# A change to a kernel

A Trainium2 kernel in raw Bass. Each change is traced through the code before it is run; then its result is given, and at the end why.

## The inputs

From the reference program:

~~~python
kernel_name = 'mk_prb_d1_jaxref_r8_66ae17'
_drawn_inputs = setup_inputs
def setup_inputs(seed: int=0):
    np.random.seed(seed)
    _w = jnp.asarray
    def _L0_attn_setup():
        import jax, jax.numpy as jnp
        import numpy as np
        HIDDEN = 256
        HEADS = 16
        HEAD_DIM = HIDDEN // HEADS
        NEG = -10000000000.0
        key = jax.random.key(seed)
        k1, k2, k3 = jax.random.split(key, 3)
        x = jax.random.normal(k1, (2, 256, HIDDEN), dtype=jnp.float32)
        w_qkv = jax.random.normal(k2, (HIDDEN, 3 * HIDDEN), dtype=jnp.float32) / np.sqrt(HIDDEN)
        w_out = jax.random.normal(k3, (HIDDEN, HIDDEN), dtype=jnp.float32) / np.sqrt(HIDDEN)
        return {'x': x, 'w_qkv': w_qkv, 'w_out': w_out}
    _L0_attn_in = _L0_attn_setup()
    def _L0_ffn_setup():
        import jax, jax.numpy as jnp
        import numpy as np
        BF16 = jnp.bfloat16
        E4M3 = jnp.float8_e4m3fn
        FEATURES = 256
        HIDDEN = 1024
        B, S = (4, 256)
        def _qdot(x, w, out_dtype=BF16):
            return jnp.dot(x.astype(E4M3), w.astype(E4M3), preferred_element_type=out_dtype)
        key = jax.random.key(seed)
        k1, k2, k3 = jax.random.split(key, 3)
        x = jax.random.normal(k1, (B, S, FEATURES), dtype=BF16)
        w_gating = jax.random.normal(k2, (2, FEATURES, HIDDEN), dtype=jnp.float32) / np.sqrt(FEATURES)
        w_linear = jax.random.normal(k3, (HIDDEN, FEATURES), dtype=jnp.float32) / np.sqrt(HIDDEN)
        return {'x': x, 'w_gating': w_gating, 'w_linear': w_linear}
    _L0_ffn_in = _L0_ffn_setup()
    _d = {'L0_attn_x': _L0_attn_in['x'], 'L0_attn_w_qkv': _L0_attn_in['w_qkv'], 'L0_attn_w_out': _L0_attn_in['w_out'], 'L0_ffn_w_gating': _L0_ffn_in['w_gating'], 'L0_ffn_w_linear': _L0_ffn_in['w_linear']}
    _x0 = _d['L0_attn_x']
    _d['L0_attn_x'] = jax.random.normal(jax.random.fold_in(jax.random.key(seed), 1), (16, 256, 256), dtype=_x0.dtype)
    del _x0
    return _d
def setup_inputs(seed=0):
    import zlib
    import numpy as np
    out = dict(_drawn_inputs(seed))
    spreads = {}
    factors = {}
    for name, (base, spread) in spreads.items():
        noise = np.random.default_rng([zlib.crc32(name.encode()), seed]).standard_normal(out[name].shape)
        drawn = base * np.exp(spread * noise) if base else spread * noise
        out[name] = jnp.asarray(drawn.astype(out[name].dtype))
    for name, factor in factors.items():
        out[name] = (out[name] * factor).astype(out[name].dtype)
    return out
~~~

## The kernel

This version passes the check below. Parts that the changes do not touch are left out, as marked.

~~~python
from contextlib import ExitStack
import concourse.bass as bass
from concourse import mybir
F32 = mybir.dt.float32
F32R = mybir.dt.float32r
BF16 = mybir.dt.bfloat16
FP8 = mybir.dt.float8e4
ALU = mybir.AluOpType
ACT = mybir.ActivationFunctionType
AXIS_X = mybir.AxisListType.X
P = 128
EPS = 1e-5
MASKED = -1e30
def attention_ffn(nc, x, w_qkv, w_out, w_gating, w_linear, out):
    B, S, D = x.shape
    H = 16
    DH = D // H
    HID = w_linear.shape[0]
    KD = D // P
    TILES = B * S // P
    CT = 4
    C = CT * P
    CHUNKS = TILES // CT
    J = HID // P
    QT = S // P
    HG = 4
    G = H // HG
    PAIRS = H // 2
    UNITS = 6
    NB = 4
    ROW = P // 2 - 1
    WARM_UP = 30
    Q_SCALE = DH ** -0.5
    QLO, QHI, KHI, KLO = range(4)
    x_tiles = x.rearrange("b (t p) d -> p (b t) d", p=P)
    out_tiles = out.rearrange("b (t p) d -> b p t d", p=P)
    xt_store = nc.dram_tensor("xt_store", (B, P, 2 * KD, S), F32, kind="Internal").ap()
    ctx = ExitStack()
    with ctx:
        def sb(name, shape, dt):
            return ctx.enter_context(nc.sbuf_tensor(name, shape, dt))
        def sem(name):
            return ctx.enter_context(nc.semaphore(name))
        xres = sb("xres", [P, TILES, D], F32)
        stack = [sb(f"stack{i}", [P, PAIRS, 2, S], F32R) for i in range(NB)]
        arena = sb("arena", [P, UNITS, 2, 512], F32)
        wg_raw = arena[:, :, :, :].rearrange("p n e b -> p (n e b)")[:, 0:2 * KD * HID].rearrange("p (g k n) -> p g k n", g=2, k=KD)
        wl_raw = arena[:, :, :, :].rearrange("p n e b -> p (n e b)")[:, 2 * KD * HID:2 * KD * HID + J * D].rearrange("p (j n) -> p j n", j=J)
        w_raw = sb("w_raw", [P, KD, 4 * D], F32)
        wq_part = sb("wq_part", [P, 2, KD, 4 * D], F32R)
        wg8 = sb("wg8", [P, 2, KD, HID], FP8)
        wl8 = sb("wl8", [P, J, D], FP8)
        xn = sb("xn", [P, CT, D], F32)
        xt_part = sb("xt_part", [P, 2, KD, C], F32R)
        x8 = sb("x8", [P, KD, C], FP8)
        gate = sb("gate", [P, 2, C], BF16)
        act8 = sb("act8", [P, J, C], FP8)
        ffn = sb("ffn", [P, 2, 2, D], BF16)
        stats = sb("stats", [P, CT, 6], F32)
        mean_var = sb("mean_var", [P, CT, 2], F32)
        var_eps = sb("var_eps", [P, CT], F32)
        rstd = sb("rstd", [P, CT], F32)
        minus_half = sb("minus_half", [P, CT], F32)
        ident = sb("ident", [P, P], F32)
        zeros = sb("zeros", [2 * DH, S], F32)
        causal = sb("causal", [P, QT, P], BF16)
        masked = sb("masked", [P, 3, 512], BF16)
        xs = [sb(f"xs{i}", [P, 2, KD, S], F32R) for i in range(2)]
        qk_part = sb("qk_part", [P, 2, 4, S], F32R)
        v_aug = [sb(f"v_aug{i}", [P, QT, H, 2 * DH], F32) for i in range(3)]
        row_max = sb("row_max", [P, 2, QT, H], F32)
        neg_max = sb("neg_max", [H, S], F32R)
        o_raw = w_raw[:, 1, :].rearrange("p (g s) -> p g s", g=G)
        y = [w_raw[:, 0, i * QT * D:(i + 1) * QT * D].rearrange("p (t d) -> p t d", t=QT) for i in range(2)]
        r_den = sb("r_den", [P, QT, H], F32)
        o_norm = xn[:, 0:QT, :]
        ot_part = xt_part[:, :, :, 0:S]
        ps = ctx.enter_context(nc.psum_tensor("ps", [P, 8, 512], F32))
        gate_ps, up_ps, xt_ps = [ps[:, i, :] for i in (0, 1)], [ps[:, i, :] for i in (2, 3)], [ps[:, i, :] for i in (4, 5)]
        max_ps, exp_ps, pv_ps, misc = ps[:, 0:3, :], ps[:, 3:5, :], ps[:, 5, :], ps[:, 6:8, :]
        down_ps = [misc[:, 0, :], misc[:, 1, :]]
        x0_in = [sem(f"x0_in{i}") for i in range(2)]
        x_in = [sem(f"x_in{i}") for i in range(3)]
        wg_in = [sem(f"wg_in{i}") for i in range(2)]
        wl_in, wq_in = sem("wl_in"), sem("wq_in")
        wg_cast = sem("wg_cast")
        wl_cast, wq_scaled, wq_hi_done, wq_split = sem("wl_cast"), sem("wq_scaled"), sem("wq_hi_done"), sem("wq_split")
        const_step, consts = sem("const_step"), sem("consts")
        stats_step, stats_done, eps_added, rstd_done, xn_done = sem("stats_step"), sem("stats_done"), sem("eps_added"), sem("rstd_done"), sem("xn_done")
        xt_ready, xt_hi, x8_done, xt_lo, xt_stored = sem("xt_ready"), sem("xt_hi"), sem("x8_done"), sem("xt_lo"), sem("xt_stored")
        gate_ready, up_ready, gelu_done, act_done = sem("gate_ready"), sem("up_ready"), sem("gelu_done"), sem("act_done")
        down_ready, ffn_done, residual_done = sem("down_ready"), sem("ffn_done"), sem("residual_done")
        xs_in = [sem(f"xs_in{i}") for i in range(2)]
        qk_ready = [sem(f"qk_ready{i}") for i in range(2)]
        qk_hi = [sem(f"qk_hi{i}") for i in range(2)]
        qk_lo = [sem(f"qk_lo{i}") for i in range(2)]
        v_ones, stack_zero, stack_ones = sem("v_ones"), sem("stack_zero"), sem("stack_ones")
        v_ready, v_done = sem("v_ready"), sem("v_done")
        stacked = [sem(f"stacked{i}") for i in range(2)]
        max_ready, max_done = sem("max_ready"), sem("max_done")
        maxt_ready, neg_done, neg_in = sem("maxt_ready"), sem("neg_done"), sem("neg_in")
        exp_ready, exp_done, p_masked = sem("exp_ready"), sem("exp_done"), sem("p_masked")
        pv_ready, o_raw_done = sem("pv_ready"), sem("o_raw_done")
        o_ready, den_done, o_norm_done = sem("o_ready"), sem("den_done"), sem("o_norm_done")
        ot_ready, ot_hi, ot_lo = sem("ot_ready"), sem("ot_hi"), sem("ot_lo")
        y_ready, y_done = sem("y_ready"), sem("y_done")
        y_stored = [sem(f"y_stored{i}") for i in range(2)]
        block = ctx.enter_context(nc.Block())
        def ffn_steps(step, project):
            for c in range(CHUNKS):
                step(c, c < CHUNKS - 1, c < CHUNKS - 2)
                if c >= CHUNKS - 3 and c < CHUNKS - 1:
                    project(c - CHUNKS + 3)
        def at(c, n):
            return isinstance(c, int) and c == n
        def by_head(w, which):
            return w.rearrange("p (g j u d) -> p g u d j", g=2, u=2, d=DH) if which < 2 else w
        def by_row(w, which):
            return w.rearrange("p (g u d j) -> p g u d j", g=2, u=2, d=DH) if which < 2 else w
        def settled(eng):
            eng.nop(nofuse=True)
        def has(b):
            return 0 <= b < B
        @block.sync
        def _(sp):
            def load_x(c, n, done):
                sp.dma_start(xres[:, c * CT:(c + n) * CT, :], x_tiles[:, c * CT:(c + n) * CT, :]).then_inc(done, 16)
            for i in range(2):
                half = slice(i * CT // 2, (i + 1) * CT // 2)
                sp.dma_start(xres[:, half, :], x_tiles[:, half, :]).then_inc(x0_in[i], 16)
            for i in range(2):
                sp.dma_start(wg_raw[:, i], w_gating[i].rearrange("(k p) n -> p k n", p=P)).then_inc(wg_in[i], 16)
            load_x(1, 1, x_in[0])
            sp.dma_start(wl_raw, w_linear.rearrange("(j p) n -> p j n", p=P)).then_inc(wl_in, 16)
            load_x(2, 1, x_in[1])
            def store_xt(c):
                sp.wait_ge(xt_lo, KD * (c + 1))
                for i in range(C // S):
                    sp.dma_start(xt_store[bass.ds(c * (C // S) + i, 1)].rearrange("b p k s -> (b p) k s"),
                                 xt_part[:, :, :, i * S:(i + 1) * S].rearrange("p a k s -> p (a k) s").bitcast(F32)
                                 ).then_inc(xt_stored, 16)
            store_xt(0)
            load_x(3, CHUNKS - 3, x_in[2])
            sp.dma_start(w_raw[:, :, 0:3 * D], w_qkv.rearrange("(k p) n -> p k n", p=P)).then_inc(wq_in, 16)
            sp.dma_start(w_raw[:, :, 3 * D:4 * D], w_out.rearrange("(k p) n -> p k n", p=P)).then_inc(wq_in, 16)
            sp.wait_ge(v_ones, 4)
            for i in range(NB):
                sp.dma_start(stack[i][3:P:4, :, :, :].rearrange("p j a s -> p (j a) s").bitcast(F32),
                             zeros[:, :].unsqueeze(1).broadcast_to([2 * DH, 2 * PAIRS, S])).then_inc(stack_zero, 16)
            store_xt(1)
            sp.wait_ge(stack_zero, 16 * NB)
            for i in range(NB):
                sp.dma_start(stack[i][ROW:P:64, :, 1, :].bitcast(F32),
                             v_aug[0][0:2, 0, 0:PAIRS, :].rearrange("p h e -> p (h e)").unsqueeze(1).broadcast_to([2, PAIRS, S])
                             ).then_inc(stack_ones, 16)
            for c in range(2, CHUNKS - 3):
                store_xt(c)
            def load_xs(b):
                if b >= 2:
                    sp.wait_ge(v_ready, b - 1)
                if b == 2:
                    sp.wait_ge(xt_stored, 16 * (B - 4))
                if b == 3:
                    sp.wait_ge(xt_stored, 16 * B)
                sp.dma_start(xs[b % 2][:, :, :, :].rearrange("p a k s -> p (a k) s").bitcast(F32),
                             xt_store[b]).then_inc(xs_in[b % 2], 16)
            def fill_stack(b, g):
                sp.wait_ge(qk_lo[g], b + 1)
                if b >= NB:
                    sp.wait_ge(exp_ready, UNITS * (b - NB) + 3 * (g + 1))
                half = slice(4 * g, 4 * g + 4)
                for slot, parts in enumerate((slice(QHI, KLO), slice(QHI, KLO + 1, 2), slice(QLO, KLO, 2))):
                    sp.dma_start(stack[b % NB][slot:P:4, half, :, :].bitcast(F32),
                                 qk_part[:, g, parts, :].bitcast(F32)).then_inc(stacked[g], 16)
            def place_max(b):
                sp.wait_ge(neg_done, b + 1)
                sp.dma_start(stack[b % NB][ROW:P:64, :, 0, :].bitcast(F32), neg_max[:, :].bitcast(F32)).then_inc(neg_in, 16)
            def store_y(b):
                sp.wait_ge(y_done, b + 1)
                sp.dma_start(out_tiles[b], y[b % 2][:, :, :]).then_inc(y_stored[b % 2], 16)
            sp.wait_ge(xt_stored, 16 * (B - 6))
            load_xs(0)
            load_xs(1)
# ... lines 184 to 187 left out
            load_xs(2)
            sp.wait_ge(stack_ones, 16 * NB)
            for g in range(2):
                fill_stack(1, g)
            store_xt(CHUNKS - 1)
            for s in range(B + 4):
                if has(s - 1):
                    place_max(s - 1)
                if s >= 1 and has(s + 1):
                    fill_stack(s + 1, 1)
                if has(s - 3):
# ... lines 199 to 203 left out
            for i in range(2):
                sp.wait_ge(y_stored[i], 16 * (B // 2))
        @block.gpsimd
        def _(pool):
            chain = [0]
            def link(ins):
                chain[0] += 1
                ins.then_inc(const_step, 1)
                pool.wait_ge(const_step, chain[0])
            nc.gpsimd.memset(minus_half[:], -0.5)
            nc.gpsimd.memset(ident[:], 0.0)
            link(nc.gpsimd.memset(causal[:], 0.0))
            link(nc.gpsimd.affine_select(ident[:], ident[:], pattern=[[1, P]], compare_op=ALU.not_equal, fill=1.0,
                                         base=0, channel_multiplier=-1))
            nc.gpsimd.affine_select(causal[:, 1, :], causal[:, 1, :], pattern=[[-1, P]], compare_op=ALU.is_ge,
                                    fill=MASKED, base=0, channel_multiplier=1).then_inc(consts, 1)
            def find_rstd(c):
                pool.wait_ge(stats_done, c + 1)
                settled(pool)
                nc.gpsimd.tensor_scalar(var_eps[:], mean_var[:, :, 1], EPS, None, ALU.add).then_inc(eps_added, 1)
                pool.wait_ge(eps_added, c + 1)
                nc.gpsimd.tensor_tensor(rstd[:], var_eps[:], minus_half[:], ALU.pow).then_inc(rstd_done, 1)
            find_rstd(0)
            find_rstd(1)
            def step(c, has_next, has_stats):
                if has_stats:
                    find_rstd(c + 2)
                for i in range(2):
                    pool.wait_ge(ffn_done, 2 * c + i + 1)
                    t = c * CT + 2 * i
                    nc.gpsimd.tensor_tensor(xres[:, bass.ds(t, 2), :], xres[:, bass.ds(t, 2), :], ffn[:, i],
                                            ALU.add).then_inc(residual_done, 1)
                if at(c, 0):
                    pool.wait_ge(wq_in, 32)
                    nc.gpsimd.tensor_scalar(w_raw[:, :, 0:D], w_raw[:, :, 0:D], Q_SCALE, None, ALU.mult).then_inc(wq_scaled, 1)
            ffn_steps(step, lambda b: None)
            def mask(b, n):
                pool.wait_ge(exp_done, UNITS * b + n + 1)
                width = P if n % 3 == 0 else 2 * P
                diag = arena[:, n, :, :].rearrange("p e (h q) -> p (e h) q", q=width)[:, :, 0:P]
                nc.gpsimd.affine_select(diag, diag, pattern=[[0, 1024 // width], [1, P]], compare_op=ALU.is_ge, fill=0.0,
                                        base=0, channel_multiplier=-1).then_inc(p_masked, 1)
            for b in range(B):
                for n in range(UNITS):
                    mask(b, n)
        @block.vector
        def _(dve):
            def tile(c, i):
                return xres[:, bass.ds(c * CT + i, 1), :].rearrange("p a d -> p (a d)")
            def find_stats(c, i):
                if at(c, 0) and i % 2 == 0:
                    dve.wait_ge(x0_in[i // 2], 16)
                elif i == 0 and isinstance(c, int):
                    dve.wait_ge(x_in[min(c, 3) - 1], 16)
                if i == 0 and not isinstance(c, int):
                    dve.wait_ge(x_in[2], 16)
                ins = nc.vector.bn_stats(stats[:, i, :], tile(c, i))
                if i == CT - 1:
                    ins.then_inc(stats_step, 1)
            def aggregate(c):
                dve.wait_ge(stats_step, c + 1)
                settled(dve)
                for i in range(CT):
                    last = nc.vector.bn_aggr(mean_var[:, i, :], stats[:, i, :])
                last.then_inc(stats_done, 1)
            def normalize(c, i):
                if i == 0:
                    dve.wait_ge(rstd_done, c + 1)
                    if not at(c, 0):
                        dve.wait_ge(xt_ready, KD * c)
                ins = nc.vector.tensor_scalar(xn[:, i, :], tile(c, i), mean_var[:, i, 0:1], rstd[:, i:i + 1],
                                              ALU.subtract, ALU.mult)
                if i == CT - 1:
                    ins.then_inc(xn_done, 1)
            def split_xt(c):
                for k in range(KD):
                    dve.wait_ge(xt_hi, KD * c + k + 1)
                    nc.vector.tensor_tensor(xt_part[:, 1, k, :], xt_ps[k][:], xt_part[:, 0, k, :].bitcast(F32),
                                            ALU.subtract).then_inc(xt_lo, 1)
            for i in range(3):
                nc.vector.memset(v_aug[i][:, :, :, :], 1.0).then_inc(v_ones, 1)
            nc.vector.memset(zeros[:, :], 0.0).then_inc(v_ones, 1)
            for i in range(CT):
                find_stats(0, i)
            aggregate(0)
            for i in range(CT):
                normalize(0, i)
            dve.wait_ge(wg_in[1], 16)
            nc.vector.tensor_copy(wg8[:, 1], wg_raw[:, 1], saturate=False).then_inc(wg_cast, 1)
            for i in range(CT):
                find_stats(1, i)
            aggregate(1)
            split_xt(0)
            def step(c, has_next, has_stats):
                for j in range(J):
                    dve.wait_ge(gelu_done, J * c + j + 1)
                    dve.wait_ge(up_ready, J * c + j + 1)
                    settled(dve)
                    nc.vector.tensor_tensor(act8[:, j, :], up_ps[j % 2][:], gate[:, j % 2, :], ALU.mult, saturate=False).then_inc(act_done, 1)
                    if has_next and j < CT:
                        normalize(c + 1, j)
                    if has_stats and j >= CT:
                        find_stats(c + 2, j - CT)
                    if 1 <= c <= 4 and j == 6:
                        cols = slice((c - 1) * D, c * D)
                        dve.wait_ge(wq_hi_done, c)
                        for k in range(KD):
                            last = nc.vector.tensor_tensor(by_row(wq_part[:, 1, k, cols], c - 1), by_head(w_raw[:, k, cols], c - 1),
                                                           by_row(wq_part[:, 0, k, cols].bitcast(F32), c - 1), ALU.subtract)
                        last.then_inc(wq_split, 1)
                if has_next:
                    split_xt(c + 1)
                if has_stats:
                    aggregate(c + 2)
            def split_qk(b, u):
                dve.wait_ge(qk_hi[u], b + 1)
                nc.vector.tensor_tensor(qk_part[:, u, QLO:KLO + 1:3, :], misc[:, 1 - u, :].rearrange("p (a s) -> p a s", a=2),
                                        qk_part[:, u, QHI:KLO, :].bitcast(F32), ALU.subtract).then_inc(qk_lo[u], 1)
            def first_batches(b):
                for g in range(2):
                    split_qk(b, g)
            ffn_steps(step, first_batches)
            def find_max(b, n):
                dve.wait_ge(max_ready, UNITS * b + n + 1)
                heads, qt = (4, 0) if n % 3 == 0 else (2, 1)
                width = 512 // heads
                j0 = n // 3 * 4 + (n % 3 - 1) * 2 if qt else n // 3 * 4
                for u in range(2):
                    place = (2 * (UNITS * b + n) + u) % 3
                    for i in range(heads):
                        col = PAIRS * u + j0 + i
                        last = nc.vector.tensor_tensor_reduce(
                            masked[:, place, i * width:(i + 1) * width], max_ps[:, place, i * width:(i + 1) * width],
                            causal[:, 1 - qt:2, :].rearrange("p a k -> p (a k)"), 1.0, -3e38,
                            ALU.add, ALU.max, row_max[:, b % 2, qt, col:col + 1])
                    last.then_inc(max_done, 1)
            def negate_max(b):
                dve.wait_ge(maxt_ready, b + 1)
                if b >= 1:
                    dve.wait_ge(neg_in, 16 * b)
                nc.vector.tensor_scalar(neg_max[:, :], misc[0:H, 0, 0:S], -1.0, None, ALU.mult).then_inc(neg_done, 1)
            def normalize_o(b):
                o_ps = misc[:, :, :].rearrange("p t (h e) -> p t h e", h=H)
                dve.wait_ge(o_ready, b + 1)
                nc.vector.reciprocal(r_den[:], o_ps[:, :, :, DH]).then_inc(den_done, 1)
                dve.wait_ge(den_done, b + 1)
                nc.vector.tensor_tensor(o_norm[:, :, :].rearrange("p t (h d) -> p (t h) d", h=H),
                                        misc[:, :, :].rearrange("p t (h e) -> p (t h) e", h=H)[:, :, 0:DH],
                                        r_den[:, :, :].rearrange("p t h -> p (t h)").unsqueeze(2).broadcast_to([P, QT * H, DH]),
                                        ALU.mult).then_inc(o_norm_done, 1)
            def split_ot(b):
                dve.wait_ge(ot_hi, b + 1)
                nc.vector.tensor_tensor(ot_part[:, 1], misc[:, 1, :].rearrange("p (c s) -> p c s", c=KD),
                                        ot_part[:, 0].bitcast(F32), ALU.subtract).then_inc(ot_lo, 1)
            def add_y(b):
                dve.wait_ge(y_ready, b + 1)
                if b >= 2:
                    dve.wait_ge(y_stored[b % 2], 16 * (b // 2))
                nc.vector.tensor_tensor(y[b % 2][:, :, :], misc[:, 1, :].rearrange("p (t d) -> p t d", t=QT),
                                        xres[:, b * QT:(b + 1) * QT, :], ALU.add).then_inc(y_done, 1)
            for s in range(B + 4):
                if has(s - 3):
# ... lines 366 to 382 left out
                if has(s - 2):
                    normalize_o(s - 2)
                if has(s):
                    find_max(s, 4)
        @block.scalar
        def _(act):
            act.wait_ge(wg_in[0], 16)
            nc.scalar.copy(wg8[:, 0], wg_raw[:, 0], saturate=False).then_inc(wg_cast, 1)
            def evacuate_xt(c):
                for k in range(KD):
                    act.wait_ge(xt_ready, KD * c + k + 1)
                    settled(act)
                    nc.scalar.copy(x8[:, k, :], xt_ps[k][:], saturate=False).then_inc(x8_done, 1)
                    if k == 0 and not (isinstance(c, int) and c == 0):
                        act.wait_ge(xt_stored, 16 * (C // S) * c)
                    nc.scalar.copy(xt_part[:, 0, k, :], xt_ps[k][:]).then_inc(xt_hi, 1)
            evacuate_xt(0)
            def step(c, has_next, has_stats):
                for j in range(J):
                    act.wait_ge(gate_ready, J * c + j + 1)
                    if j >= 2:
                        act.wait_ge(act_done, J * c + j - 1)
                    nc.scalar.activation(gate[:, j % 2, :], gate_ps[j % 2][:], ACT.Gelu_apprx_tanh).then_inc(gelu_done, 1)
                    if at(c, 0) and j >= J // 2:
                        rows = slice(2 * j - J, 2 * j - J + 2)
                        act.wait_ge(wl_in, 16)
                        nc.scalar.copy(wl8[:, rows, :], wl_raw[:, rows, :], saturate=False).then_inc(wl_cast, 1)
                    if 1 <= c <= 4 and j == 4:
                        if c == 1:
                            act.wait_ge(wq_scaled, 1)
                        cols = slice((c - 1) * D, c * D)
                        for k in range(KD):
                            last = nc.scalar.copy(by_row(wq_part[:, 0, k, cols], c - 1), by_head(w_raw[:, k, cols], c - 1))
                        last.then_inc(wq_hi_done, 1)
                if has_next:
                    evacuate_xt(c + 1)
                for i in range(2):
                    act.wait_ge(down_ready, 2 * c + i + 1)
                    if not (isinstance(c, int) and c == 0):
                        act.wait_ge(residual_done, 2 * c + i - 1)
                    nc.scalar.copy(ffn[:, i], down_ps[i].rearrange("p (t d) -> p t d", t=2)).then_inc(ffn_done, 1)
            def evacuate_qk(b, u):
                act.wait_ge(qk_ready[u], b + 1)
                if b >= 1:
                    act.wait_ge(stacked[u], 48 * b)
                nc.scalar.copy(qk_part[:, u, QHI:KLO, :], misc[:, 1 - u, :].rearrange("p (a s) -> p a s", a=2)).then_inc(qk_hi[u], 1)
            def evacuate_v(b):
                act.wait_ge(v_ready, b + 1)
                if b < 3:
                    act.wait_ge(v_ones, 3)
                else:
                    act.wait_ge(pv_ready, 2 * (b - 2))
                nc.scalar.copy(v_aug[b % 3][:, :, :, 0:DH], misc[:, 0, :].rearrange("p (t h d) -> p t h d", t=QT, h=H)).then_inc(v_done, 1)
            def save_o(b, u):
                act.wait_ge(pv_ready, 2 * b + u + 1)
                if b >= 1:
                    act.wait_ge(o_ready, b)
                nc.scalar.copy(o_raw[:, 2 * u:2 * u + 2, :], pv_ps.rearrange("p (g s) -> p g s", g=2)).then_inc(o_raw_done, 1)
            def exponent(b, n):
                act.wait_ge(exp_ready, UNITS * b + n + 1)
                if b >= 1 and n % 3 == 0:
                    act.wait_ge(pv_ready, 2 * (b - 1) + n // 3 + 1)
                nc.scalar.activation(arena[:, n, :, :], exp_ps, ACT.Exp).then_inc(exp_done, 1)
            def round_ot(b):
                act.wait_ge(ot_ready, b + 1)
                if b == 0:
                    act.wait_ge(xt_stored, 16 * B)
                nc.scalar.copy(ot_part[:, 0], misc[:, 1, :].rearrange("p (c s) -> p c s", c=KD)).then_inc(ot_hi, 1)
            def first_batches(b):
                for g in range(2):
                    evacuate_qk(b, g)
                if b == 0:
                    evacuate_v(0)
# ... lines 456 to 476 left out
                    exponent(s - 1, 2)
        @block.tensor
        def _(pe):
            def transpose_x(c):
                pe.wait_ge(xn_done, c + 1)
                for k in range(KD):
                    if not (isinstance(c, int) and c == 0):
                        pe.wait_ge(xt_lo, KD * (c - 1) + k + 1)
                    for i in range(CT):
                        last = nc.tensor.transpose(xt_ps[k][:, i * P:(i + 1) * P], xn[:, i, k * P:(k + 1) * P], ident[:])
                    last.then_inc(xt_ready, 1)
            pe.wait_ge(consts, 1)
            for i in range(WARM_UP):
                nc.tensor.transpose(gate_ps[0][:, 0:P], ident[:], ident[:])
            transpose_x(0)
            pe.wait_ge(wg_cast, 2)
            def step(c, has_next, has_stats):
                started = not (isinstance(c, int) and c == 0)
                pe.wait_ge(x8_done, KD * (c + 1))
                for j in range(J):
                    if started or j >= 2:
                        pe.wait_ge(gelu_done, J * c + j - 1)
                        settled(pe)
                    for k in range(KD):
                        last = nc.tensor.matmul(gate_ps[j % 2][:], wg8[:, 0, k, j * P:(j + 1) * P], x8[:, k, :],
                                                start=(k == 0), stop=(k == KD - 1))
                    last.then_inc(gate_ready, 1)
                    if started or j >= 2:
                        pe.wait_ge(act_done, J * c + j - 1)
                        settled(pe)
                    for k in range(KD):
                        last = nc.tensor.matmul(up_ps[j % 2][:], wg8[:, 1, k, j * P:(j + 1) * P], x8[:, k, :],
                                                start=(k == 0), stop=(k == KD - 1))
                    last.then_inc(up_ready, 1)
                if has_next:
                    transpose_x(c + 1)
                if not started:
                    pe.wait_ge(wl_cast, J // 2)
                for i in range(2):
                    if c >= CHUNKS - 2:
                        pe.wait_ge(*((v_done, 1) if i == 0 and c == CHUNKS - 2 else (qk_lo[1 - i], c - CHUNKS + 3)))
                    elif started:
                        pe.wait_ge(ffn_done, 2 * (c - 1) + i + 1)
                        settled(pe)
                    for t in range(2):
                        for j in range(J):
                            tok = (2 * i + t) * P
                            if i == t == 0 and j in (0, J - 1):
                                pe.wait_ge(act_done, J * c + (J - 1 if j == 0 else J))
                                settled(pe)
                            last = nc.tensor.matmul(down_ps[i][:, t * D:(t + 1) * D], act8[:, j, tok:tok + P], wl8[:, j, :],
                                                    start=(j == 0), stop=(j == J - 1))
                    last.then_inc(down_ready, 1)
            TERMS = [(a, z, kt) for a, z in ((0, 0), (0, 1), (1, 0)) for kt in range(KD)]
            def project_qk(b, u):
                if u == 0:
                    pe.wait_ge(xs_in[b % 2], 16 * (b // 2 + 1))
                for s in range(2):
                    col = s * D + u * P
                    for i, (a, z, kt) in enumerate(TERMS):
                        last = nc.tensor.matmul(misc[:, 1 - u, s * S:(s + 1) * S], wq_part[:, a, kt, col:col + P],
                                                xs[b % 2][:, z, kt, :], start=(i == 0), stop=(i == len(TERMS) - 1))
                last.then_inc(qk_ready[u], 1)
            def project_v(b):
                for t in range(QT):
                    for i, (a, z, kt) in enumerate(TERMS):
                        last = nc.tensor.matmul(misc[:, 0, t * D:(t + 1) * D], xs[b % 2][:, z, kt, t * P:(t + 1) * P],
                                                wq_part[:, a, kt, 2 * D:3 * D], start=(i == 0), stop=(i == len(TERMS) - 1))
                last.then_inc(v_ready, 1)
            def first_batches(b):
                if b == 0:
                    pe.wait_ge(wq_split, 4)
                for g in range(2):
                    pe.wait_ge(ffn_done, 2 * (CHUNKS - 2 + b) - g)
                    project_qk(b, g)
                if b == 0:
                    pe.wait_ge(qk_lo[1], 1)
                    project_v(0)
# ... lines 555 to 610 left out
            def transpose_max(b):
                pe.wait_ge(max_done, 2 * UNITS * (b + 1))
                for t in range(QT):
                    last = nc.tensor.transpose(misc[0:H, 0, t * P:(t + 1) * P], row_max[:, b % 2, t, :], ident[:])
                last.then_inc(maxt_ready, 1)
            def transpose_o(b):
                pe.wait_ge(o_raw_done, 2 * (b + 1))
                for t in range(QT):
                    for g in range(G):
                        last = nc.tensor.transpose(misc[:, t, g * P:(g + 1) * P], o_raw[:, g, t * P:(t + 1) * P], ident[:])
                last.then_inc(o_ready, 1)
            def transpose_back(b):
                pe.wait_ge(o_norm_done, b + 1)
                for c in range(KD):
                    for t in range(QT):
                        last = nc.tensor.transpose(misc[:, 1, c * S + t * P:c * S + (t + 1) * P],
                                                   o_norm[:, t, c * P:(c + 1) * P], ident[:])
                last.then_inc(ot_ready, 1)
            def project_out(b):
                pe.wait_ge(ot_lo, b + 1)
                for t in range(QT):
                    for i, (a, z, c) in enumerate(TERMS):
                        last = nc.tensor.matmul(misc[:, 1, t * D:(t + 1) * D], ot_part[:, z, c, t * P:(t + 1) * P],
                                                wq_part[:, a, c, 3 * D:4 * D], start=(i == 0), stop=(i == len(TERMS) - 1))
                last.then_inc(y_ready, 1)
            pe.wait_ge(act_done, J * CHUNKS)
            for s in range(B + 4):
                if has(s - 1):
# ... lines 639 to 661 left out
                if has(s + 2):
                    pe.wait_ge(*((y_done, s - 2) if s >= 3 else (qk_lo[0], s + 2) if s >= 1 else (ffn_done, 2 * CHUNKS)))
                    project_qk(s + 2, 0)
                if has(s - 2):
# ... lines 666 to 668 left out
                if has(s + 1):
                    pe.wait_ge(*((neg_done, s) if s >= 1 else (ffn_done, 2 * CHUNKS - 1)))
                    project_v(s + 1)
                if has(s):
# ... lines 673 to 691 left out
_INS = ["L0_attn_x", "L0_attn_w_qkv", "L0_attn_w_out", "L0_ffn_w_gating", "L0_ffn_w_linear"]
_OUTS = [((16, 256, 256), "float32")]
def kernel(**inputs):
# ... lines 695 to 700 left out
    for name in _INS:
        a = _np.ascontiguousarray(inputs[name])
        arrays[f"in_{name}_dram"] = a
        args.append(nc.dram_tensor(f"in_{name}_dram", a.shape, _mybir.dt.from_np(a.dtype), kind="ExternalInput").ap())
    for i, (shape, dtype) in enumerate(_OUTS):
        dt = _mybir.dt.from_np(_np.dtype(dtype))
        args.append(nc.dram_tensor(f"out_{i}_dram", shape, dt, kind="ExternalOutput").ap())
# ... lines 708 to 712 left out
~~~

## The check

Each version is built for the chip and then run in the instruction-level simulator with its race detector on. The run must end, and the outputs must be finite and agree with the reference within bounds. A version can fail by a data race, a semaphore race, a deadlock, NaN or inf, wrong values, a read of memory that it has not written, or a refusal by the build. The simulator fills memory that was never written with NaN and refuses most reads of bytes that still belong to an earlier tile.

## Change 1, to the kernel above

~~~diff
--- before.py
+++ after.py
@@ -58,9 +58,7 @@
         ffn = sb("ffn", [P, 2, 2, D], BF16)
         stats = sb("stats", [P, CT, 6], F32)
         mean_var = sb("mean_var", [P, CT, 2], F32)
-        var_eps = sb("var_eps", [P, CT], F32)
         rstd = sb("rstd", [P, CT], F32)
-        minus_half = sb("minus_half", [P, CT], F32)
         ident = sb("ident", [P, P], F32)
         zeros = sb("zeros", [2 * DH, S], F32)
         causal = sb("causal", [P, QT, P], BF16)
@@ -80,13 +78,13 @@
         max_ps, exp_ps, pv_ps, misc = ps[:, 0:3, :], ps[:, 3:5, :], ps[:, 5, :], ps[:, 6:8, :]
         down_ps = [misc[:, 0, :], misc[:, 1, :]]
         x0_in = [sem(f"x0_in{i}") for i in range(2)]
-        x_in = [sem(f"x_in{i}") for i in range(3)]
+        x_in = [sem(f"x_in{i}") for i in range(CHUNKS - 1)]
         wg_in = [sem(f"wg_in{i}") for i in range(2)]
         wl_in, wq_in = sem("wl_in"), sem("wq_in")
-        wg_cast = sem("wg_cast")
+        wg_cast = [sem(f"wg_cast{i}") for i in range(2)]
         wl_cast, wq_scaled, wq_hi_done, wq_split = sem("wl_cast"), sem("wq_scaled"), sem("wq_hi_done"), sem("wq_split")
         const_step, consts = sem("const_step"), sem("consts")
-        stats_step, stats_done, eps_added, rstd_done, xn_done = sem("stats_step"), sem("stats_done"), sem("eps_added"), sem("rstd_done"), sem("xn_done")
+        stats_step, stats_done, rstd_done, xn_done = sem("stats_step"), sem("stats_done"), sem("rstd_done"), sem("xn_done")
         xt_ready, xt_hi, x8_done, xt_lo, xt_stored = sem("xt_ready"), sem("xt_hi"), sem("x8_done"), sem("xt_lo"), sem("xt_stored")
         gate_ready, up_ready, gelu_done, act_done = sem("gate_ready"), sem("up_ready"), sem("gelu_done"), sem("act_done")
         down_ready, ffn_done, residual_done = sem("down_ready"), sem("ffn_done"), sem("residual_done")
@@ -128,11 +126,16 @@
             for i in range(2):
                 half = slice(i * CT // 2, (i + 1) * CT // 2)
                 sp.dma_start(xres[:, half, :], x_tiles[:, half, :]).then_inc(x0_in[i], 16)
-            for i in range(2):
-                sp.dma_start(wg_raw[:, i], w_gating[i].rearrange("(k p) n -> p k n", p=P)).then_inc(wg_in[i], 16)
+            def load_wg(i):
+                half = slice(i * HID // 2, (i + 1) * HID // 2)
+                sp.dma_start(wg_raw[:, :, :, half].rearrange("p g k n -> p (g k) n"),
+                             w_gating.rearrange("g (k p) n -> p (g k) n", p=P)[:, :, half]).then_inc(wg_in[i], 16)
+            load_wg(0)
             load_x(1, 1, x_in[0])
+            load_wg(1)
             sp.dma_start(wl_raw, w_linear.rearrange("(j p) n -> p j n", p=P)).then_inc(wl_in, 16)
             load_x(2, 1, x_in[1])
+            load_x(3, 1, x_in[2])
             def store_xt(c):
                 sp.wait_ge(xt_lo, KD * (c + 1))
                 for i in range(C // S):
@@ -140,21 +143,22 @@
                                  xt_part[:, :, :, i * S:(i + 1) * S].rearrange("p a k s -> p (a k) s").bitcast(F32)
                                  ).then_inc(xt_stored, 16)
             store_xt(0)
-            load_x(3, CHUNKS - 3, x_in[2])
             sp.dma_start(w_raw[:, :, 0:3 * D], w_qkv.rearrange("(k p) n -> p k n", p=P)).then_inc(wq_in, 16)
             sp.dma_start(w_raw[:, :, 3 * D:4 * D], w_out.rearrange("(k p) n -> p k n", p=P)).then_inc(wq_in, 16)
-            sp.wait_ge(v_ones, 4)
-            for i in range(NB):
-                sp.dma_start(stack[i][3:P:4, :, :, :].rearrange("p j a s -> p (j a) s").bitcast(F32),
+            load_x(4, 1, x_in[3])
+            for c in range(1, CHUNKS - 3):
+                store_xt(c)
+                if c + 4 < CHUNKS:
+                    load_x(c + 4, 1, x_in[c + 3])
+                if c == 1:
+                    sp.wait_ge(v_ones, 4)
+                sp.dma_start(stack[c - 1][3:P:4, :, :, :].rearrange("p j a s -> p (j a) s").bitcast(F32),
                              zeros[:, :].unsqueeze(1).broadcast_to([2 * DH, 2 * PAIRS, S])).then_inc(stack_zero, 16)
-            store_xt(1)
             sp.wait_ge(stack_zero, 16 * NB)
             for i in range(NB):
                 sp.dma_start(stack[i][ROW:P:64, :, 1, :].bitcast(F32),
                              v_aug[0][0:2, 0, 0:PAIRS, :].rearrange("p h e -> p (h e)").unsqueeze(1).broadcast_to([2, PAIRS, S])
                              ).then_inc(stack_ones, 16)
-            for c in range(2, CHUNKS - 3):
-                store_xt(c)
             def load_xs(b):
                 if b >= 2:
                     sp.wait_ge(v_ready, b - 1)
@@ -210,7 +214,6 @@
                 chain[0] += 1
                 ins.then_inc(const_step, 1)
                 pool.wait_ge(const_step, chain[0])
-            nc.gpsimd.memset(minus_half[:], -0.5)
             nc.gpsimd.memset(ident[:], 0.0)
             link(nc.gpsimd.memset(causal[:], 0.0))
             link(nc.gpsimd.affine_select(ident[:], ident[:], pattern=[[1, P]], compare_op=ALU.not_equal, fill=1.0,
@@ -220,9 +223,7 @@
             def find_rstd(c):
                 pool.wait_ge(stats_done, c + 1)
                 settled(pool)
-                nc.gpsimd.tensor_scalar(var_eps[:], mean_var[:, :, 1], EPS, None, ALU.add).then_inc(eps_added, 1)
-                pool.wait_ge(eps_added, c + 1)
-                nc.gpsimd.tensor_tensor(rstd[:], var_eps[:], minus_half[:], ALU.pow).then_inc(rstd_done, 1)
+                nc.gpsimd.tensor_scalar(rstd[:], mean_var[:, :, 1], EPS, -0.5, ALU.add, ALU.pow).then_inc(rstd_done, 1)
             find_rstd(0)
             find_rstd(1)
             def step(c, has_next, has_stats):
@@ -233,9 +234,11 @@
                     t = c * CT + 2 * i
                     nc.gpsimd.tensor_tensor(xres[:, bass.ds(t, 2), :], xres[:, bass.ds(t, 2), :], ffn[:, i],
                                             ALU.add).then_inc(residual_done, 1)
-                if at(c, 0):
+                if at(c, 1):
                     pool.wait_ge(wq_in, 32)
                     nc.gpsimd.tensor_scalar(w_raw[:, :, 0:D], w_raw[:, :, 0:D], Q_SCALE, None, ALU.mult).then_inc(wq_scaled, 1)
+            nc.gpsimd.memset(zeros[:, :], 0.0).then_inc(v_ones, 1)
+            nc.gpsimd.memset(v_aug[2][:, :, :, :], 1.0).then_inc(v_ones, 1)
             ffn_steps(step, lambda b: None)
             def mask(b, n):
                 pool.wait_ge(exp_done, UNITS * b + n + 1)
@@ -253,10 +256,8 @@
             def find_stats(c, i):
                 if at(c, 0) and i % 2 == 0:
                     dve.wait_ge(x0_in[i // 2], 16)
-                elif i == 0 and isinstance(c, int):
-                    dve.wait_ge(x_in[min(c, 3) - 1], 16)
-                if i == 0 and not isinstance(c, int):
-                    dve.wait_ge(x_in[2], 16)
+                elif i == 0:
+                    dve.wait_ge(x_in[c - 1], 16)
                 ins = nc.vector.bn_stats(stats[:, i, :], tile(c, i))
                 if i == CT - 1:
                     ins.then_inc(stats_step, 1)
@@ -280,41 +281,48 @@
                     dve.wait_ge(xt_hi, KD * c + k + 1)
                     nc.vector.tensor_tensor(xt_part[:, 1, k, :], xt_ps[k][:], xt_part[:, 0, k, :].bitcast(F32),
                                             ALU.subtract).then_inc(xt_lo, 1)
-            for i in range(3):
+            for i in range(2):
                 nc.vector.memset(v_aug[i][:, :, :, :], 1.0).then_inc(v_ones, 1)
-            nc.vector.memset(zeros[:, :], 0.0).then_inc(v_ones, 1)
             for i in range(CT):
                 find_stats(0, i)
             aggregate(0)
             for i in range(CT):
                 normalize(0, i)
-            dve.wait_ge(wg_in[1], 16)
-            nc.vector.tensor_copy(wg8[:, 1], wg_raw[:, 1], saturate=False).then_inc(wg_cast, 1)
+            dve.wait_ge(wg_in[0], 16)
+            half = slice(0, HID // 2)
+            nc.vector.tensor_copy(wg8[:, :, :, half], wg_raw[:, :, :, half], saturate=False).then_inc(wg_cast[0], 1)
             for i in range(CT):
                 find_stats(1, i)
+            dve.wait_ge(wg_in[1], 16)
+            half = slice(HID // 2, HID)
+            nc.vector.tensor_copy(wg8[:, 1, :, half], wg_raw[:, 1, :, half], saturate=False).then_inc(wg_cast[1], 1)
             aggregate(1)
-            split_xt(0)
+            def split_wq(i):
+                cols = slice(i * D, (i + 1) * D)
+                dve.wait_ge(wq_hi_done, i + 1)
+                for k in range(KD):
+                    last = nc.vector.tensor_tensor(by_row(wq_part[:, 1, k, cols], i), by_head(w_raw[:, k, cols], i),
+                                                   by_row(wq_part[:, 0, k, cols].bitcast(F32), i), ALU.subtract)
+                last.then_inc(wq_split, 1)
             def step(c, has_next, has_stats):
                 for j in range(J):
                     dve.wait_ge(gelu_done, J * c + j + 1)
                     dve.wait_ge(up_ready, J * c + j + 1)
                     settled(dve)
                     nc.vector.tensor_tensor(act8[:, j, :], up_ps[j % 2][:], gate[:, j % 2, :], ALU.mult, saturate=False).then_inc(act_done, 1)
-                    if has_next and j < CT:
-                        normalize(c + 1, j)
-                    if has_stats and j >= CT:
-                        find_stats(c + 2, j - CT)
-                    if 1 <= c <= 4 and j == 6:
-                        cols = slice((c - 1) * D, c * D)
-                        dve.wait_ge(wq_hi_done, c)
-                        for k in range(KD):
-                            last = nc.vector.tensor_tensor(by_row(wq_part[:, 1, k, cols], c - 1), by_head(w_raw[:, k, cols], c - 1),
-                                                           by_row(wq_part[:, 0, k, cols].bitcast(F32), c - 1), ALU.subtract)
-                        last.then_inc(wq_split, 1)
+                    if c == 0 and j == 0:
+                        split_xt(0)
+                    if has_next and j % 2 == 0:
+                        normalize(c + 1, j // 2)
+                if has_stats:
+                    for i in range(CT):
+                        find_stats(c + 2, i)
                 if has_next:
                     split_xt(c + 1)
                 if has_stats:
                     aggregate(c + 2)
+                if 2 <= c <= 5:
+                    split_wq(c - 2)
             def split_qk(b, u):
                 dve.wait_ge(qk_hi[u], b + 1)
                 nc.vector.tensor_tensor(qk_part[:, u, QLO:KLO + 1:3, :], misc[:, 1 - u, :].rearrange("p (a s) -> p a s", a=2),
@@ -386,15 +394,14 @@
                     find_max(s, 4)
         @block.scalar
         def _(act):
-            act.wait_ge(wg_in[0], 16)
-            nc.scalar.copy(wg8[:, 0], wg_raw[:, 0], saturate=False).then_inc(wg_cast, 1)
             def evacuate_xt(c):
                 for k in range(KD):
                     act.wait_ge(xt_ready, KD * c + k + 1)
                     settled(act)
                     nc.scalar.copy(x8[:, k, :], xt_ps[k][:], saturate=False).then_inc(x8_done, 1)
-                    if k == 0 and not (isinstance(c, int) and c == 0):
-                        act.wait_ge(xt_stored, 16 * (C // S) * c)
+                if c >= 1:
+                    act.wait_ge(xt_stored, 16 * (C // S) * c)
+                for k in range(KD):
                     nc.scalar.copy(xt_part[:, 0, k, :], xt_ps[k][:]).then_inc(xt_hi, 1)
             evacuate_xt(0)
             def step(c, has_next, has_stats):
@@ -403,22 +410,26 @@
                     if j >= 2:
                         act.wait_ge(act_done, J * c + j - 1)
                     nc.scalar.activation(gate[:, j % 2, :], gate_ps[j % 2][:], ACT.Gelu_apprx_tanh).then_inc(gelu_done, 1)
+                    if at(c, 0) and j == 1:
+                        half = slice(HID // 2, HID)
+                        act.wait_ge(wg_in[1], 16)
+                        nc.scalar.copy(wg8[:, 0, :, half], wg_raw[:, 0, :, half], saturate=False).then_inc(wg_cast[1], 1)
                     if at(c, 0) and j >= J // 2:
                         rows = slice(2 * j - J, 2 * j - J + 2)
                         act.wait_ge(wl_in, 16)
                         nc.scalar.copy(wl8[:, rows, :], wl_raw[:, rows, :], saturate=False).then_inc(wl_cast, 1)
-                    if 1 <= c <= 4 and j == 4:
-                        if c == 1:
+                    if 2 <= c <= 5 and j == 4:
+                        if c == 2:
                             act.wait_ge(wq_scaled, 1)
-                        cols = slice((c - 1) * D, c * D)
+                        cols = slice((c - 2) * D, (c - 1) * D)
                         for k in range(KD):
-                            last = nc.scalar.copy(by_row(wq_part[:, 0, k, cols], c - 1), by_head(w_raw[:, k, cols], c - 1))
+                            last = nc.scalar.copy(by_row(wq_part[:, 0, k, cols], c - 2), by_head(w_raw[:, k, cols], c - 2))
                         last.then_inc(wq_hi_done, 1)
                 if has_next:
                     evacuate_xt(c + 1)
                 for i in range(2):
                     act.wait_ge(down_ready, 2 * c + i + 1)
-                    if not (isinstance(c, int) and c == 0):
+                    if c >= 1:
                         act.wait_ge(residual_done, 2 * c + i - 1)
                     nc.scalar.copy(ffn[:, i], down_ps[i].rearrange("p (t d) -> p t d", t=2)).then_inc(ffn_done, 1)
             def evacuate_qk(b, u):
@@ -480,7 +491,7 @@
             def transpose_x(c):
                 pe.wait_ge(xn_done, c + 1)
                 for k in range(KD):
-                    if not (isinstance(c, int) and c == 0):
+                    if c >= 1:
                         pe.wait_ge(xt_lo, KD * (c - 1) + k + 1)
                     for i in range(CT):
                         last = nc.tensor.transpose(xt_ps[k][:, i * P:(i + 1) * P], xn[:, i, k * P:(k + 1) * P], ident[:])
@@ -489,11 +500,13 @@
             for i in range(WARM_UP):
                 nc.tensor.transpose(gate_ps[0][:, 0:P], ident[:], ident[:])
             transpose_x(0)
-            pe.wait_ge(wg_cast, 2)
+            pe.wait_ge(wg_cast[0], 1)
             def step(c, has_next, has_stats):
-                started = not (isinstance(c, int) and c == 0)
+                started = c >= 1
                 pe.wait_ge(x8_done, KD * (c + 1))
                 for j in range(J):
+                    if not started and j == J // 2:
+                        pe.wait_ge(wg_cast[1], 2)
                     if started or j >= 2:
                         pe.wait_ge(gelu_done, J * c + j - 1)
                         settled(pe)
~~~

### Trace

1. The hunks, in order.
- Buffers `var_eps` and `minus_half` go.
- Semaphores: `x_in` becomes 7 (CHUNKS=8), `wg_cast` becomes a pair, `eps_added` goes.
- sync: `load_wg(i)` loads column halves. Chunks of x load one at a time. `stack` zeroing is spread over the `store_xt` loop for c=1..4, with `stack_ones` after it.
- gpsimd: rstd in one `tensor_scalar`; Q scaling at c=1; memsets of `zeros` and `v_aug[2]`.
- vector: waits on `x_in[c - 1]`; two memsets; split `wg8` casts; `split_xt(0)` inside step 0; normalize at even j; stats at the end of the step; `split_wq` at c=2..5.
- scalar: `evacuate_xt` does both x8 copies first; a quarter of `wg8` is cast at c=0, j=1; wq_hi at c=2..5.
- tensor: `wg_cast[0]` at 1, `wg_cast[1]` at 2 at j=4; `started` is simplified.

2. Removed names. Printed uses of `var_eps`, `minus_half` and `eps_added` are all in gpsimd and are gone. The unprinted bodies concern attention scores and output plumbing; nothing printed hints that they use them. SBUF use shrinks.

3. Gating DMA. `w_gating` is (2,256,1024). Merging (g k) needs g stride = 2 × k stride: 262144 = 2×131072, true. In `wg_raw`, g stride 2048 = 2×1024, true. Both sides are [128, 4, 512], for columns 0:512 and 512:1024. Together they cover the 4096 floats; wl follows at 4096:6144, the end of the arena. No overlap.

4. Who writes `wg8` before PE reads it? DVE waits `wg_in[0]` at 16 and casts `wg8[:, :, :, 0:512]` for both g, then `wg_cast[0]`=1. PE waits for it before j=0. j=0..3 use columns 0:512 only. At j=4 PE waits `wg_cast[1]` for 2, the sum of one DVE increment (g=1) and one ACT increment (g=0). Only two increments exist, so 2 means both. ACT writes g=0 columns 512:1024 while PE may read columns 0:512: the byte runs are disjoint (k=0 at 512:1024, k=1 at 1536:2048, against 0:512 and 1024:1536). The ACT cast needs gate_ready 2, which PE issues without `wg_cast[1]`. No cycle. The cast operand has three free dimensions, within the four of an operand.

5. rstd. `tensor_scalar(rstd, mean_var[:, :, 1], EPS, -0.5, ALU.add, ALU.pow)` gives (var+eps)^-0.5, the old value. Operands are SBUF fp32 with immediates, and gpsimd used pow before. Write after read: `find_rstd(1)` waits `stats_done` 2, which `aggregate(1)` raises after `normalize(0)` in DVE order. In the middle, step c runs normalize(c+1) at j=0,2,4,6, then aggregate(c+2), then Pool overwrites rstd. `mean_var` is overwritten only after normalize(c+1) waited `rstd_done` c+2, so Pool has finished reading it.

6. Chunk arrival. `find_stats(c)` waits `x_in[c-1]`. Loads: chunk 1→x_in[0], 2→[1], 3→[2], 4→[3]; in the loop c=1→chunk 5, x_in[4]; c=2→6, [5]; c=3→7, [6]; c=4 loads none. Step 3 needs chunk 5, issued after `store_xt(1)`, which needs `xt_lo` 4 from the end of step 0. Step 5 needs chunk 7, issued after `store_xt(3)`, from the end of step 2. No cycle. Each DMA has its own semaphore, so no partial counts mix.

7. `v_ones` now gets increments from two engines: SP waits 4, ACT still waits 3. Can different increments meet 3? DVE's memsets precede its `aggregate(1)`; Pool's memsets come after `find_rstd(1)`, which waits `stats_done` 2. The order is therefore v_aug[0], v_aug[1], zeros, v_aug[2], and the third increment is always zeros. But 3 no longer proves v_aug[2] is filled.

8. Is ACT's write to `v_aug[2]` ordered after that memset? SP waits `v_ones` 4 at loop c=1, before issuing `store_xt(2)`. ACT's `evacuate_xt(3)` waits `xt_stored` 96, which includes both DMAs of `store_xt(2)`. `evacuate_v` first runs after step 5. The wait on 3 is weak, but a wait on 4 is already behind ACT.

9. `stack_ones` reads `v_aug[0][0:2]`, later overwritten by `evacuate_v(0)`; it has moved closer in time. SP issues it after `store_xt(4)`, then `load_xs(0)`, whose `xs_in[0]` PE awaits before the projection that leads to `evacuate_v(0)`. The ones DMA uses the lowest engines (leading dimension 2) and `load_xs` uses all 16. The Trainium skill's DMA page states that a later descriptor's completion on one engine's queue means earlier ones there have finished reading. Reading is what matters here. Writes to the stack rows are covered by the SP waits on `stack_zero` 64 and, before `fill_stack(1, g)`, on `stack_ones`. The indices `stack[c - 1]`, c=1..4, cover all NB=4.

10. `evacuate_xt` and `split_xt`. ACT copies x8 k=0 (bank 4) and k=1 (bank 5), then waits for the store, then the hi copies. DVE reads bank 4 only after xt_hi for k=0, when ACT has only bank 5 left. DVE reads bank 5 after xt_hi for k=1. No bank clash. PE rewrites bank 4+k after `xt_lo`, which lies behind both ACT reads. `evacuate_xt(1)` waits `xt_stored` 32: `store_xt(0)` needs `xt_lo` 2 from `split_xt(0)` at step 0, j=0, which needs only gelu_done 1, up_ready 1 and xt_hi 2. All are reachable, since `evacuate_xt(0)` precedes the ACT step.

11. normalize and PE. At c=0, j=0 DVE waits `rstd_done` 2 and `xt_ready` 2, both already due. xn_done 2 comes at j=6; PE transposes after its j loop, which needs only act_done up to 6. PE does not block DVE.

12. Q weights. Pool scales at c=1 after ffn_done 4 and `wq_in` 32 (both DMAs). ACT waits `wq_scaled` at c=2, j=4; Pool needs only step 1 results, plus `find_rstd(3)` from DVE step 1. No cycle. ACT does columns 0, 256, 512, 768 at c=2,3,4,5; DVE does `split_wq(0..3)` at the ends of the same steps with wq_hi_done 1..4. `wq_split` reaches 4 at the end of step 5, just before DVE's `first_batches(0)`; PE waits 4 in its own `first_batches(0)`, after step 5. DVE does not need that projection to finish step 5. Later reuse of `w_raw` as `o_raw` and `y` follows PE work that waited wq_split 4.

13. SP order for ring progress. `evacuate_xt(5)` waits `xt_stored` 160; `store_xt(4)` needs `xt_lo` 10 from step 3. SP then waits only `stack_zero` and `xt_stored` 160, both self-resolving, before the left-out lines 184 to 187, which are unchanged and whose order against later stores cannot be read here.

14. Weighing. The riskiest access is ACT's late write to `v_aug[2]` under `wait_ge(v_ones, 3)` after the memset moved to Pool; SP's wait on 4 ahead of `store_xt(2)` and ACT's `xt_stored` 96 close it, and the increments themselves are ordered by `stats_done`. The `stack_ones` read of `v_aug[0]` is next and rests on same-queue read order. No fault stands; the forecast is a pass.

Verdict before the run: it passes the check (chance of passing: 85 in 100).

### Result

The version was refused by the build.

~~~text
AssertionError: tensor_scalar on nc.gpsimd: op0=add and op1=pow must each be one of bypass, add, subtract, mult, max, min, is_equal, is_gt, is_ge, is_le, is_lt, the Pool engine's TENSOR_SCALAR op set (neuron-cc: NCC_IXCG966 "Instruction engine check failed (Pool)"; a bit-vector op pair is a Vector-engine-only form there, NCC_IBIR766). not_equal and the bit-vector ops run on nc.vector.tensor_scalar; divide, pow, mod and abs_max on neither engine's tensor_scalar
  line 721, in kernel: attention_ffn(nc, *args)
  line 210, in attention_ffn: @block.gpsimd
  line 227, in _: find_rstd(0)
  line 226, in find_rstd: nc.gpsimd.tensor_scalar(rstd[:], mean_var[:, :, 1], EPS, -0.5, ALU.add, ALU.pow).then_inc(rstd_done, 1)
~~~

## Trying a fix

The build refuses `find_rstd(0)`: `nc.gpsimd.tensor_scalar` got op0=add and op1=pow, and pow is outside the Pool engine's TENSOR_SCALAR set. The change set this off by fusing the add of EPS and the power -0.5 into that one line. Before it, `tensor_scalar` did only the add; the power was a `tensor_tensor` over `minus_half`, a form the passing kernel builds. The message says that pow fits neither engine's `tensor_scalar`, so moving the line to DVE would not help. A repair that keeps the add and this power on Pool has to supply a tensor of -0.5 and, because two dependent Pool instructions return, a completion wait or an explicit drain between them. `rstd` can hold the sum, so `var_eps` stays removed. The other printed Pool `tensor_scalar` uses mult, and no other printed `tensor_scalar` uses pow.

~~~diff
--- before.py
+++ after.py
@@ -60,4 +60,5 @@
         mean_var = sb("mean_var", [P, CT, 2], F32)
         rstd = sb("rstd", [P, CT], F32)
+        minus_half = sb("minus_half", [P, CT], F32)
         ident = sb("ident", [P, P], F32)
         zeros = sb("zeros", [2 * DH, S], F32)
@@ -85,5 +86,5 @@
         wl_cast, wq_scaled, wq_hi_done, wq_split = sem("wl_cast"), sem("wq_scaled"), sem("wq_hi_done"), sem("wq_split")
         const_step, consts = sem("const_step"), sem("consts")
-        stats_step, stats_done, rstd_done, xn_done = sem("stats_step"), sem("stats_done"), sem("rstd_done"), sem("xn_done")
+        stats_step, stats_done, eps_added, rstd_done, xn_done = sem("stats_step"), sem("stats_done"), sem("eps_added"), sem("rstd_done"), sem("xn_done")
         xt_ready, xt_hi, x8_done, xt_lo, xt_stored = sem("xt_ready"), sem("xt_hi"), sem("x8_done"), sem("xt_lo"), sem("xt_stored")
         gate_ready, up_ready, gelu_done, act_done = sem("gate_ready"), sem("up_ready"), sem("gelu_done"), sem("act_done")
@@ -215,4 +216,5 @@
                 ins.then_inc(const_step, 1)
                 pool.wait_ge(const_step, chain[0])
+            nc.gpsimd.memset(minus_half[:], -0.5)
             nc.gpsimd.memset(ident[:], 0.0)
             link(nc.gpsimd.memset(causal[:], 0.0))
@@ -224,5 +226,7 @@
                 pool.wait_ge(stats_done, c + 1)
                 settled(pool)
-                nc.gpsimd.tensor_scalar(rstd[:], mean_var[:, :, 1], EPS, -0.5, ALU.add, ALU.pow).then_inc(rstd_done, 1)
+                nc.gpsimd.tensor_scalar(rstd[:], mean_var[:, :, 1], EPS, None, ALU.add).then_inc(eps_added, 1)
+                pool.wait_ge(eps_added, c + 1)
+                nc.gpsimd.tensor_tensor(rstd[:], rstd[:], minus_half[:], ALU.pow).then_inc(rstd_done, 1)
             find_rstd(0)
             find_rstd(1)
~~~

Both Pool instructions are now forms that the passing kernel used. `eps_added` rises once per chunk, so its wait of `c + 1` matches. Writing the sum into `rstd` is safe because `stats_done` follows DVE's earlier normalize, and DVE reads only after `rstd_done`. One small buffer and one semaphore return. The main risk is a second fault hidden by the build stop, for instance in the shared `v_ones` count or the later `stack_ones` read; both appear ordered, so a pass is likely. Chance of passing: 86 in 100.

The patched version passed the check.

The pass confirms that the builder accepts the add and the power as two Pool instructions, and that the values and orderings hold in the simulator; the patched version was not run on a chip. The patch cures the fault for the check. It gives up the fused instruction and the removal of `minus_half` and `eps_added`, while `var_eps` stays removed. The wait on `eps_added` orders the power's read of `rstd` after the add's write; no version without it was run, so the pass does not show that the wait has to be there.

## Why change 1 failed

The rule that decides the case comes from the message: each ALU op of a Pool `tensor_scalar` must belong to the set for that instruction, whatever the same engine accepts elsewhere. Operands, dtypes and semaphore values play no part. Before the change, these lines were protected by the split: `tensor_scalar` had a single op, `ALU.add`, and `ALU.pow` stood in `tensor_tensor`, a different instruction that the builder accepts.

On a chip. The build refuses this version, so no program exists and nothing reaches a chip.

The trace in hindsight. Step 5 went wrong. It closed legality with "Operands are SBUF fp32 with immediates, and gpsimd used pow before". The earlier `pow` was in `tensor_tensor`, so it showed nothing about `tensor_scalar`; acceptance was carried from one instruction to another unchecked. In the printed code before the change, Pool's `tensor_scalar` took only `ALU.add` or `ALU.mult`. That code also kept a buffer filled with -0.5, a temporary and a semaphore for a power that a second scalar op seemed to offer. The detour was a hint that the fused form is refused, though not proof.

Step 2 counted the removed names as mere savings and missed that they served this detour. The patched version brings back `minus_half` and `eps_added`, and passes without `var_eps`. Step 14 ranked ordering risks and left out this new instruction, so its "No fault stands" was false as well. The orderings argued in steps 7 to 9 stay in the patched version, which passed.

To carry over. When a change gives a Pool `tensor_scalar` a new ALU op, by fusing instructions or otherwise, check each ALU op against the set that this instruction takes on that engine; the same op accepted in `tensor_tensor` is no evidence.
